# A change to a kernel

A Trainium2 kernel in raw Bass. Each change is traced through the code before it is run; then its result is given, and at the end why.

## The inputs

The reference program's inputs, by name, type and shape:

~~~text
L0_attn_a_batch: float32 [2, 2048, 256]
L0_attn_a_W_qkv: float32 [256, 768]
L0_attn_a_u_qkv: float32 [768]
L0_attn_a_sigma_qkv: float32 [1]
L0_attn_a_W_proj: float32 [256, 256]
L0_attn_a_u_proj: float32 [256]
L0_attn_a_sigma_proj: float32 [1]
L0_attn_b_W1: float32 [256, 256]
L0_attn_b_b1: float32 [256]
L0_attn_b_W2: float32 [16, 256]
L0_attn_b_b2: float32 [16]
L0_attn_b_W3: float32 [16, 256]
L0_attn_b_b3: float32 [16]
L0_attn_b_A: float32 [256, 16]
L0_ffn_gate_w: float32 [8, 256]
L0_ffn_gate_b: float32 [8]
L0_ffn_w1: float32 [8, 256, 256]
L0_ffn_b1: float32 [8, 256]
L0_ffn_w3: float32 [8, 256, 256]
L0_ffn_b3: float32 [8, 256]
L0_ffn_w2: float32 [8, 256, 256]
L0_ffn_b2: float32 [8, 256]
L0_ffn_ws1: float32 [512, 256]
L0_ffn_bs1: float32 [512]
L0_ffn_ws3: float32 [512, 256]
L0_ffn_bs3: float32 [512]
L0_ffn_ws2: float32 [256, 512]
L0_ffn_bs2: float32 [256]
~~~

## The kernel

This version passes the check below. Parts that the changes do not touch are left out, as marked.

~~~python
import concourse.bass as bass
from concourse import mybir
from contextlib import ExitStack
P = 128
B, N, D = 2, 2048, 256
H, HD = 16, 16
KC = D // P
TOK = B * N
CH = 512
TPC = CH // P
NCH = TOK // CH
EXP = 8
# ... lines 13 to 18 left out
HPG = 4
NG = H // HPG
NU = B * NG
QCH = N // CH
KT = N // P
PACK = 3 * HD
MROW = PACK
NPIECE = 3 * NE + 2
ROWS = 64 + MROW + 1
HALF_LD = 14 * 16
STEPS = [(c, j) for c in range(QCH) for j in range(TPC * (c + 1))]
# ... lines 30 to 36 stand in the diff
    for _c in range(_i // TPC + 1):
        _w = min(CH, (_i + 1) * P - _c * CH)
# ... lines 39 to 45 stand in the diff
    lo = total * (k - MAX_FROM) / (MAX_BY - MAX_FROM)
    hi = total * (k + 1 - MAX_FROM) / (MAX_BY - MAX_FROM)
    at, n = 0, []
    for bank, (_, _, w, hb, _) in enumerate(BANKS):
        if lo <= at < hi:
            n.append(bank)
        at += w * hb
    return n
def build(nc, x_in, wqkv_in, uqkv_in, sqkv_in, wproj_in, uproj_in, sproj_in,
          wffn_in, b13_in, b2_in, gb_in, bd_in, out, phases=5):
    f32, f32r, bf16 = mybir.dt.float32, mybir.dt.float32r, mybir.dt.bfloat16
    ALU = mybir.AluOpType
    ACT = mybir.ActivationFunctionType
    AX = mybir.AxisListType
    qk_s = nc.dram_tensor("qk_split", [2, 2 * D, TOK], f32, kind="Internal").ap()
    v_s = nc.dram_tensor("v_ones", [TOK, H * 32], f32, kind="Internal").ap()
    w_s = nc.dram_tensor("w_split", [NPIECE, 2, P, KC * D], f32, kind="Internal").ap()
    ctx = ExitStack()
    with ctx:
        def sb(name, shape, dt=f32, stack=ctx):
            return stack.enter_context(nc.sbuf_tensor(name, shape, dt))
        def sem(name):
            return ctx.enter_context(nc.semaphore(name))
# ... lines 69 to 71 left out
        xt = [[sb(f"xt{p}{h}", [P, KC, CH], f32r, tok) for h in range(2)] for p in range(2)]
        tok.close()
        pr = [sb(f"pr{i}", [P, HPG, CH]) for i in range(2)]
        osb = sb("osb", [P, CH])
        rdb = sb("rdb", [P, CH])
# ... lines 77 to 81 left out
        ones = sb("ones", [P, P])
        ident = sb("ident", [P, P])
        att = ExitStack()
        identb = sb("identb", [P, P], bf16, att)
        mask_qk = sb("mask_qk", [P, P], bf16, att)
        mask_kq = sb("mask_kq", [P, P], bf16, att)
        wph = sb("wph", [P, NG, D], f32r, att)
        wpl = sb("wpl", [P, NG, D], f32r, att)
        wraw = [sb(f"wraw{i}", [P, KC * D], f32r, att) for i in range(2)]
        whi = [sb(f"whi{i}", [P, KC * D], f32r, att) for i in range(2)]
# ... lines 92 to 105 left out
        sg = sb("sg", [P, 2], f32, prj)
        rs = sb("rs", [P, 2], f32, prj)
        sp_in = sb("sp_in", [P, 2], f32, prj)
        scl = sb("scl", [P, 2], f32, prj)
# ... lines 110 to 126 stand in the diff
        w2 = [[sb(f"w2_{e}_{h}", [P, KC, D], f32r, ffn) for h in range(2)] for e in range(NE)]
        wd = [sb(f"wd_{h}", [P, KC, GW], f32r, ffn) for h in range(2)]
        b13 = sb("b13", [P, 2, NE * KC], f32, ffn)
        b2 = sb("b2", [EXP + 1, D], f32, ffn)
# ... lines 131 to 134 left out
        gate_t = sb("gate_t", [EXP + 1, CH], f32, ffn)
# ... lines 136 to 141 left out
        hh = [[sb(f"hh{p}{h}", [P, KC, CH], f32r, hst) for h in range(2)] for p in range(2)]
        sil = [sb(f"sil{p}", [P, CH], f32, hst) for p in range(2)]
        hf = [sb(f"hf{p}", [P, CH], f32, hst) for p in range(2)]
# ... lines 145 to 156 left out
        tr = [ps(f"tr{k}", [P, CH], pa) for k in range(2)]
        pa2 = ExitStack()
        pqk = [ps(f"pqk{m}", [P, CH], pa2) for m in range(4)]
        pv_ = [ps(f"pv{k}", [P, 2, H, HD], pa2) for k in range(2)]
        pa2.close()
        pup = [[ps(f"pup{p}{k}", [P, CH], pa2) for k in range(2)] for p in range(2)]
        py = [ps(f"py{k}", [P, 2, D], pa2) for k in range(2)]
        pa2.close()
        pd = [ps(f"pd{t}", [P, CH], pa2) for t in range(TPC)]
        pa2.close()
        pa.close()
        ps2 = [ps(f"ps2_{k}", [P, 2, CH], pa) for k in range(2)]
        ps1 = [ps(f"ps1_{k}", [P, CH], pa) for k in range(2)]
# ... lines 170 to 176 stand in the diff
        s_tr, s_xhi, s_xlo = sem("s_tr"), sem("s_xhi"), sem("s_xlo")
        s_lg, s_lgd, s_ex, s_gate, s_gt, s_gts = (sem(n) for n in ("s_lg", "s_lgd", "s_ex", "s_gate", "s_gt", "s_gts"))
        s_rt = sem("s_rt")
        s_qk, s_qhi, s_qlo, s_vp, s_ve = (sem(n) for n in ("s_qk", "s_qhi", "s_qlo", "s_vp", "s_ve"))
        s_qout = [sem("s_qout0"), sem("s_qout1")]
        s_ld = [[sem(f"s_ld{p}{h}") for h in range(2)] for p in range(2)]
        s_lv = [sem("s_lv0"), sem("s_lv1")]
# ... lines 184 to 190 stand in the diff
        s_ws = [sem("s_ws0"), sem("s_ws1")]
        s_we = [sem(f"s_we{e}") for e in range(NE)]
        s_wd = sem("s_wd")
        names = ("up_a", "up_b", "silu", "h", "h_hi", "h_lo", "y", "acc")
        F = {ph: {n: sem(f"s_{n}_{ph}") for n in names} for ph in "CE"}
        s_dp, s_dz, s_dab, s_de, s_du, s_dl, s_dr, s_dm, s_dx, s_dbc = (
            sem(n) for n in ("s_dp", "s_dz", "s_dab", "s_de", "s_du", "s_dl", "s_dr", "s_dm", "s_dx", "s_dbc"))
        s_out = sem("s_out")
# ... lines 199 to 201 left out
        def pairs(eng, count, body, peel_last=False):
            turns = count // 2 - (1 if peel_last else 0)
            with eng.Fori(0, turns) as i:
                body(2 * i, 0, False)
                body(2 * i + 1, 1, False)
            if peel_last:
                body(count - 2, 0, False)
                body(count - 1, 1, True)
        def wait_apart(eng, semaphore, value):
            if not isinstance(value, int):
                value = eng.to_reg(value)
            eng.wait_ge(s_const, 1)
            eng.wait_ge(semaphore, value)
        def units(eng, body):
            body(0, 0, True, False)
            with eng.Fori(0, (NU - 2) // 2) as i:
                body(2 * i + 1, 1, False, False)
                body(2 * i + 2, 0, False, False)
            body(NU - 1, 1, False, True)
        @block.sync
        def _(sp):
# ... lines 223 to 227 left out
            sp.dma_start(sp_in[:, 1:2], sproj_in[None, :].to_broadcast([P, 1])).then_inc(s_w, 16)
            wp_v = wproj_in.rearrange("(g h d) n -> h d g n", h=HPG, d=HD)
            sp.wait_ge(s_dconst, 1)
            for h in range(HPG):
# ... lines 232 to 248 stand in the diff
                for r0 in (MROW, 64 + MROW):
                    sp.dma_start(qp[p][r0:r0 + 1, :, t0:t0 + N // 2].bitcast(f32),
                                 kp[p][MROW + 1:MROW + 2, 0:HPG - 1:2, t0:t0 + N // 2].bitcast(f32)).then_inc(s_ld[p][half], 16)
                for base, parts in ((0, (0, 0, 1)), (D, (0, 1, 0))):
                    for s in range(2):
                        for n, hl in enumerate(parts):
                            src = qk_s[hl, bass.ds(g * (HPG * HD) + base, HPG * HD), bass.ds(b * N + t0, N // 2)]
                            src = src.rearrange("(r s f) t -> s f r t", r=2, s=2)[s]
                            r0 = 64 * s + HD * n
                            if base == 0:
                                packed = qp[p][r0:r0 + HD, :, t0:t0 + N // 2]
# ... lines 260 to 301 stand in the diff
                for i in range(2):
                    sp.wait_ge(s_ws[i], 32 * (NPIECE // 2))
                sp.dma_start(b13[:, :, :], b13_in).then_inc(s_ffnc, 16)
                sp.dma_start(b2[:, :], b2_in).then_inc(s_ffnc, 16)
                sp.dma_start(gb[:, :, :], gb_in[None, None, :].to_broadcast([P, TPC, EXP])).then_inc(s_ffnc, 16)
                sp.dma_start(bd[:, :], bd_in[None, :].to_broadcast([P, DW])).then_inc(s_ffnc, 16)
# ... lines 308 to 319 left out
            def emit(c, p, last):
                if phases >= 5:
                    sp.wait_ge(F["E"]["acc"], c * (2 * NE) + 2 * NE + 2)
                sp.dma_start(o_v[bass.ds(c, 1)].rearrange("o p t d -> (o p) t d"), x[:, bass.ds(c * TPC, TPC), :]).then_inc(s_out, 16)
            if phases == 4:
                sp.wait_ge(s_dx, NCH)
            if phases == 3:
                sp.wait_ge(F["C"]["acc"], NCH * 2 * NE + 2)
            if phases == 2:
                sp.wait_ge(s_xa, 2 * QCH * NU)
            pairs(sp, NCH, emit)
            sp.wait_ge(s_out, 16 * NCH)
        @block.gpsimd
        def _(pool):
            pool.memset(mhalf[:, :], -0.5).then_inc(s_const, 1)
            pool.memset(ones[:, :], 1.0).then_inc(s_const, 1)
# ... lines 336 to 344 left out
                               base=0, pattern=[[-1, P]], channel_multiplier=1).then_inc(s_const, 1)
            pool.affine_select(out=mask_kq[:, :], in_=mask_kq[:, :], compare_op=ALU.is_ge, fill=NEG,
                               base=0, pattern=[[1, P]], channel_multiplier=-1).then_inc(s_const, 1)
            def inverse_std(n):
# ... lines 349 to 354 stand in the diff
            pool.tensor_tensor(rs[:, :], sg[:, :], mhalf[:, 0:2], ALU.pow).then_inc(s_sig, 1)
            with pool.Fori(1, NCH) as n:
                inverse_std(n)
            def raw(k, i):
                pool.dma_start(wraw[i][:, :].bitcast(f32), wffn_in[bass.ds(k, 1)].rearrange("o p n -> (o p) n")).then_inc(s_wr[i], 16)
# ... lines 360 to 372 stand in the diff
                pool.tensor_copy(whi[i][:, :], wraw[i][:, :].bitcast(f32)).then_inc(s_wh, 1)
                pool.wait_ge(s_wh, n + 1)
                pool.tensor_tensor(wraw[i][:, :], wraw[i][:, :].bitcast(f32), whi[i][:, :].bitcast(f32),
                                   ALU.subtract).then_inc(s_wl, 1)
                pool.wait_ge(s_wl, n + 1)
                pool.dma_start(w_s[bass.ds(n, 1), 0].rearrange("o p n -> (o p) n"), whi[i][:, :].bitcast(f32)).then_inc(s_ws[i], 16)
                pool.dma_start(w_s[bass.ds(n, 1), 1].rearrange("o p n -> (o p) n"), wraw[i][:, :].bitcast(f32)).then_inc(s_ws[i], 16)
                if not (end and c == QCH - 1):
                    if not (begin and c == 0):
                        pool.wait_ge(s_ws[1 - i], turn * 32 + (32 if i == 1 else 0))
                    raw(n + 1, 1 - i)
            def finish_unit(u, begin, end):
                for c in range(QCH):
                    finish(u, c, begin, end)
# ... lines 387 to 394 stand in the diff
                    finish_unit(u, False, False)
                finish_unit(NU - 1, False, True)
            if phases >= 3:
                with pool.Fori(NCH, NPREP[phases]) as n:
                    inverse_std(n)
        @block.scalar
        def _(act):
# ... lines 402 to 405 left out
            def evacuate(c, p, last):
                if not last:
                    split_high(c + 1, 1 - p)
                if not isinstance(c, int) or c >= 2:
                    act.wait_ge(s_qout[p], c // 2 * 48)
                for m in range(4):
                    act.wait_ge(s_qk, c * 4 + m + 1)
                    act.activation(qst[p][0][:, m, :], pqk[m][:, :], ACT.Copy).then_inc(s_qhi, 1)
                for k in range(2):
                    act.wait_ge(s_vp, c * 2 + k + 1)
                    act.activation(vst[p][:, 2 * k:2 * k + 2, :, 0:HD], pv_[k][:, :, :, :],
                                   ACT.Copy).then_inc(s_ve, 1)
            split_high(0, 0)
            act.wait_ge(s_dconst, 1)
            evacuate(0, 0, False)
            evacuate(1, 1, False)
            with act.Fori(1, NCH // 2 - 1) as i:
# ... lines 423 to 426 left out
            def transposed_max(u, begin):
                if not begin:
                    act.wait_ge(s_m, u * 64)
                act.wait_ge(s_mt, u + 1)
                act.activation(mneg_t[:, :], pp[0:HPG * KT, 0, 0:P], ACT.Copy).then_inc(s_mts, 1)
            def exps(u, p, begin, end):
                for k, (c, j) in enumerate(STEPS):
                    w0 = max(0, j - TPC * c) * P
                    if not (begin and k < PRING):
                        act.wait_ge(s_pv, u * NSTEP + (k - PRING + 1))
                    for r in range(2):
                        act.wait_ge(s_s2, u * (2 * NSTEP) + (2 * k + r + 1))
                        act.activation(pr[k % PRING][:, 2 * r:2 * r + 2, w0:CH], ps2[r][:, :, w0:CH],
                                       ACT.Exp, scale=HD ** -0.5).then_inc(s_ex2, 1)
                    if k == MAX_BY and not end:
                        transposed_max(u + 1, False)
            if phases >= 2:
                for p in range(2):
                    act.wait_ge(s_qout[p], NCH // 2 * 48)
# ... lines 446 to 453 left out
            def experts(S, n0, g0, q0):
                def body(c, p, last):
                    for e in range(NE):
# ... lines 457 to 467 left out
                        if not last:
# ... lines 469 to 473 left out
            def softplus(c, p, last):
# ... lines 475 to 482 left out
            if phases >= 3:
# ... lines 484 to 486 left out
                pairs(act, NCH, experts(F["C"], NCH, 0, 0), peel_last=phases == 3)
            if phases >= 4:
                pairs(act, NCH, softplus, peel_last=phases == 4)
            if phases >= 5:
                gate_exp(NCH + 1)
                pairs(act, NCH, experts(F["E"], 3 * NCH, NCH + 1, NCH), peel_last=True)
        @block.tensor
        def _(pe):
# ... lines 495 to 498 left out
            def transposes(n, begin=False, g=None, q=None):
                pe.wait_ge(s_xn, n + 1)
                if not begin:
# ... lines 502 to 524 left out
            transposes(0, begin=True)
            pe.wait_ge(s_xlo, KC)
            pe.wait_ge(s_sig, 2)
            for n, (k0, k1) in enumerate(((0, KC), (KC, KC + NG))):
                for k in range(k0, k1):
                    mm = pe.matmul(tr[0][:, n:n + 1], ones[:, :], vsq[:, k:k + 1], start=(k == k0), stop=(k == k1 - 1))
# ... lines 531 to 542 left out
            pe.matmul(tr[0][:, 8:10], ones[:, :], u2s[:, 0:2], start=True, stop=True).then_inc(s_sig, 1)
            pe.wait_ge(s_sig, 20)
            def project(c, p, last):
                if not last:
                    transposes(c + 1)
                pe.wait_ge(s_xlo, c * KC + KC)
                for m in range(4):
                    if not isinstance(c, int) or c > 0:
                        pe.wait_ge(s_qlo, c * 4 + (m - 3))
# ... lines 552 to 556 left out
                for t in range(TPC):
                    if t % 2 == 0 and (not isinstance(c, int) or c > 0):
                        pe.wait_ge(s_ve, c * 2 + (t // 2 - 1))
# ... lines 560 to 567 left out
            project(0, 0, False)
            project(1, 1, False)
            with pe.Fori(1, NCH // 2 - 1) as i:
                project(2 * i, 0, False)
# ... lines 572 to 585 stand in the diff
                        mm = pe.matmul(o[:, w - P:w], identb[:, :], mask_qk[:, :], start=False, stop=True)
                mm.then_inc(s_s1, 1)
            def transpose_max(u, wait_free):
                if wait_free is not None:
                    wait_apart(pe, s_xa, wait_free)
                wait_apart(pe, s_pm, u + 1)
                pe.transpose(pp[0:HPG * KT, 0, 0:P], mneg[:, :], ident[:, :]).then_inc(s_mt, 1)
            def scores(u, p, k, r, begin):
                c, j = STEPS[k]
                w0 = max(0, j - TPC * c) * P
                if not (begin and k == 0):
                    pe.wait_ge(s_ex2, u * (2 * NSTEP) + (2 * k + r - 1))
                for s in range(2):
                    h = 2 * r + s
                    mm = pe.matmul(ps2[r][:, s, w0:CH], kp[p][0:ROWS, h, j * P:(j + 1) * P],
                                   qp[p][0:ROWS, h // 2, c * CH + w0:(c + 1) * CH], start=True, stop=j < TPC * c)
                if j >= TPC * c:
                    for s in range(2):
                        mm = pe.matmul(ps2[r][:, s, w0:w0 + P], identb[:, :], mask_kq[:, :], start=False, stop=True)
                mm.then_inc(s_s2, 1)
            def values(u, p, k, begin):
                c, j = STEPS[k]
                w0 = max(0, j - TPC * c) * P
                pe.wait_ge(s_ex2, u * (2 * NSTEP) + (2 * k + 2))
                if j == 0 and not (begin and c == 0):
                    pe.wait_ge(s_oc, u * QCH + c)
                for h in range(HPG):
                    mm = pe.matmul(po[32 * h:32 * h + 32, w0:CH], vt[p][:, j, 32 * h:32 * h + 32],
                                   pr[k % PRING][:, h, w0:CH], start=(j == 0), stop=(j == TPC * c + TPC - 1))
                mm.then_inc(s_pv, 1)
            def project_out(n, g, half, begin, after_max):
                if half == 0:
                    pe.wait_ge(s_al, n + 1)
                if not (begin and half == 0):
                    pe.wait_ge(s_xa, n * 2 + half)
                if after_max is not None:
                    pe.wait_ge(s_mts, after_max)
                for t in range(2):
                    ts = slice((2 * half + t) * P, (2 * half + t + 1) * P)
                    mm = three(pp[:, t, :], ah[:, ts], al[:, ts],
                               wph[:, bass.ds(g, 1), :].rearrange("p g n -> p (g n)"),
                               wpl[:, bass.ds(g, 1), :].rearrange("p g n -> p (g n)"), True, True)
                mm.then_inc(s_pj, 1)
            def unit(u, p, begin, end):
                turn = u // 2
                pe.wait_ge(s_lv[p], turn * 16 + (HPG + 1) * 16)
                pe.wait_ge(s_m, u * 64 + 64)
                def next_max(banks):
                    for bank in banks:
                        if bank == 0:
# ... lines 636 to 642 stand in the diff
                        scores(u, p, k, 0, begin)
                        next_max(banks[0:1])
                        scores(u, p, k, 1, begin)
                        next_max(banks[1:3])
                    if k >= LAG:
                        values(u, p, k - LAG, begin)
                    next_max(banks[3:])
                    if k in (PROJ[3][0], PROJ[3][1]) and not begin:
                        n = u * QCH - 1
                        project_out(n, (u - 1) % NG, PROJ[3].index(k), False, u + 1 if k == PROJ[3][0] else None)
                    for c in range(QCH - 1):
                        if k in PROJ[c]:
                            project_out(u * QCH + c, u % NG, PROJ[c].index(k), begin and c == 0,
                                        u + 1 if begin and c == 0 else None)
                    if k == MAX_BY and not end:
                        transpose_max(u + 1, (u * QCH + QCH - 1) * 2)
# ... lines 659 to 666 stand in the diff
                    project_out(NU * QCH - 1, NG - 1, half, False, None)
            def experts(S, n0, g0, q0, weights):
                def up(c, p, e, k):
                    v = KC * e + k
# ... lines 671 to 674 left out
                    for q, done in enumerate(("up_a", "up_b")):
# ... lines 676 to 678 left out
                        mm.then_inc(S[done], 1)
                def down(c, e):
                    pe.wait_ge(S["h_lo"], c * (2 * NE) + (2 * e + 2))
                    for half in range(2):
                        pe.wait_ge(S["acc"], c * (2 * NE) + (2 * e + half + 1))
                        for t in range(2):
                            ts = slice((2 * half + t) * P, (2 * half + t + 1) * P)
                            if e == EXP:
                                if t == 0 and half == 0:
                                    pe.wait_ge(s_gts, c + (q0 + 1))
                                pe.matmul(py[half][:, t, :], gate_t[:, ts], b2[:, :], start=True, stop=False)
                            for kk in range(KC):
                                mm = three(py[half][:, t, :], hh[e % 2][0][:, kk, ts], hh[e % 2][1][:, kk, ts],
# ... lines 692 to 694 left out
                def body(c, p, last):
                    for e in range(NE):
# ... lines 697 to 702 left out
                        if not last:
# ... lines 704 to 709 left out
            def gate_stage(c, p, last):
# ... lines 711 to 717 left out
                if not last:
                    transposes(c + (2 * NCH + 1), g=NCH + 1, q=NCH)
            if phases >= 3:
                pe.wait_ge(s_wd, 64)
                pe.wait_ge(s_xa, 2 * QCH * NU)
                transposes(NCH)
                logits(NCH, 0)
                pairs(pe, NCH, experts(F["C"], NCH, 0, 0, True), peel_last=phases == 3)
            if phases >= 4:
                pe.wait_ge(F["C"]["acc"], NCH * 2 * NE + 2)
                pairs(pe, NCH, gate_stage, peel_last=phases == 4)
            if phases >= 5:
                pe.wait_ge(s_dx, NCH)
                logits(3 * NCH, 0)
                pairs(pe, NCH, experts(F["E"], 3 * NCH, NCH + 1, NCH, False), peel_last=True)
        @block.vector
        def _(dve):
            def statistics(n, t0):
                for t in range(TPC):
                    i = dve.bn_stats(stats[:, t, :], x[:, bass.ds(t0 + t, 1), :].rearrange("p o d -> p (o d)"))
# ... lines 738 to 744 left out
            def normalise(n, t0):
                dve.wait_ge(s_rstd, n + 1)
                if not isinstance(n, int) or n > 0:
                    dve.wait_ge(s_tr, n * KC)
                for t in range(TPC):
                    i = dve.tensor_scalar(xn[:, t, :], x[:, bass.ds(t0 + t, 1), :].rearrange("p o d -> p (o d)"),
                                          mv[:, t, 0:1], rstd[:, t:t + 1], ALU.subtract, ALU.mult)
                i.then_inc(s_xn, 1)
            def split_low(n, p):
                for k in range(KC):
                    dve.wait_ge(s_xhi, n * KC + k + 1)
                    dve.tensor_tensor(xt[p][1][:, k, :], tr[k][:, :], xt[p][0][:, k, :].bitcast(f32),
                                      ALU.subtract).then_inc(s_xlo, 1)
# ... lines 758 to 760 left out
            def route_logits(g):
# ... lines 762 to 767 left out
                dve.tensor_tensor(lg[:, :, :], lg[:, :, :], over(mx), ALU.subtract).then_inc(s_lgd, 1)
            def route(g):
                at = [2]
                def step(ins):
                    at[0] += 1
                    ins.then_inc(s_rt, 1)
                    dve.wait_ge(s_rt, g * ROUTE + at[0])
                dve.wait_ge(s_ex, g + 1)
                step(dve.tensor_reduce(mx[:, :], sc[:, :, :], AX.X, ALU.add))
                step(dve.reciprocal(mx[:, :], mx[:, :]))
                step(dve.tensor_tensor(sc[:, :, :], sc[:, :, :], over(mx), ALU.mult))
                for src, hot in ((sc, oh), (lg, eq)):
                    step(dve.tensor_reduce(mx[:, :], src[:, :, :], AX.X, ALU.max))
                    step(dve.tensor_tensor(eq[:, :, :], src[:, :, :], over(mx), ALU.is_equal))
                    step(dve.tensor_tensor(eq[:, :, :], eq[:, :, :], rev[:, :, :], ALU.mult))
                    step(dve.tensor_reduce(mx[:, :], eq[:, :, :], AX.X, ALU.max))
                    step(dve.tensor_tensor(hot[:, :, :], eq[:, :, :], over(mx), ALU.is_equal))
                    if hot is oh:
                        step(dve.scalar_tensor_tensor(lg[:, :, :], oh[:, :, :], -2.0, sc[:, :, :], ALU.mult, ALU.add))
                step(dve.tensor_tensor(eq[:, :, :], eq[:, :, :], oh[:, :, :], ALU.add))
                assert at[0] == ROUTE, at[0]
                dve.tensor_tensor(gate[:, :, 0:EXP], sc[:, :, :], eq[:, :, :], ALU.mult).then_inc(s_gate, 1)
            for ph in "CE":
                dve.sem_inc(F[ph]["h"], 2)
                dve.sem_inc(F[ph]["acc"], 2)
                dve.sem_inc(F[ph]["y"], 4)
            dve.memset(wp_raw[:, :, :], 0.0)
# ... lines 795 to 800 stand in the diff
            split_low(0, 0)
            dve.wait_ge(s_w, 9 * 16)
            for k in range(KC):
                dve.tensor_tensor_reduce(out=prod[:, k * 3 * D:(k + 1) * 3 * D], in0=wq_raw[:, k, :], in1=ub[:, 0:3 * D], scale=1.0, scalar=0.0,
                                         op0=ALU.mult, op1=ALU.add, accum_out=vr[:, k:k + 1])
            for k in range(NG):
                i = dve.tensor_tensor_reduce(out=prod[:, KC * 3 * D + k * D:KC * 3 * D + (k + 1) * D], in0=wp_raw[:, k, :], in1=ub[:, 3 * D:4 * D], scale=1.0,
                                             scalar=0.0, op0=ALU.mult, op1=ALU.add, accum_out=vr[:, KC + k:KC + k + 1])
            i.then_inc(s_sig, 1)
            dve.wait_ge(s_sig, 1)
            dve.tensor_tensor(vsq[:, :], vr[:, :], vr[:, :], ALU.mult).then_inc(s_sig, 1)
# ... lines 812 to 814 left out
            dve.tensor_scalar(vn[:, 0:KC], vr[:, 0:KC], rn[:, 0:1], None, ALU.mult)
            dve.tensor_scalar(vn[:, KC:KC + NG], vr[:, KC:KC + NG], rn[:, 1:2], None, ALU.mult).then_inc(s_sig, 1)
# ... lines 817 to 819 left out
            dve.tensor_tensor(u2q[:, :], u2[:, :], u2[:, :], ALU.mult).then_inc(s_sig, 1)
# ... lines 821 to 826 left out
            dve.tensor_tensor(scl[:, :], rs[:, :], sp_in[:, :], ALU.mult).then_inc(s_sig, 1)
            dve.wait_ge(s_sig, 14)
            dve.tensor_scalar(wq_raw[:, :, :], wq_raw[:, :, :], scl[:, 0:1], None, ALU.mult).then_inc(s_sig, 1)
            dve.tensor_scalar(wp_raw[:, :, :], wp_raw[:, :, :], scl[:, 1:2], None, ALU.mult).then_inc(s_sig, 1)
# ... lines 831 to 834 left out
            dve.tensor_tensor(wq_hl[1][:, :, :], wq_raw[:, :, :], wq_hl[0][:, :, :].bitcast(f32),
                              ALU.subtract).then_inc(s_sig, 1)
            dve.tensor_tensor(wpl[:, :, :], wp_raw[:, :, :], wph[:, :, :].bitcast(f32), ALU.subtract).then_inc(s_sig, 1)
            dve.wait_ge(s_xr, (NCH - 1) * 16)
            def low_parts(c, p, last):
                if not last:
                    statistics(c + 1, (c + 1) * TPC)
                    normalise(c + 1, (c + 1) * TPC)
                    split_low(c + 1, 1 - p)
                for m in range(4):
                    dve.wait_ge(s_qhi, c * 4 + m + 1)
# ... lines 846 to 855 stand in the diff
                    dve.wait_ge(s_mt, u)
# ... lines 857 to 871 stand in the diff
                dve.tensor_tensor(xs, xs, pp[:, :, :], ALU.add).then_inc(s_xa, 1)
            def unit(u, p, begin, end):
# ... lines 874 to 880 stand in the diff
                        n, v = u * QCH - 1, u - 1
                        add_out(n, v // NG * KT + (QCH - 1) * TPC, PROJ[3].index(k))
# ... lines 883 to 903 stand in the diff
                def body(c, p, last):
                    nt = (c + 1) % NCH * TPC
                    n, g = c + (n0 + 1), c + (g0 + 1)
                    def add_expert(e):
                        for half in range(2):
                            dve.wait_ge(S["y"], c * (2 * NE) + (2 * e + half + 5))
                            for t in range(2):
                                tile = 2 * half + t
                                xs = x[:, bass.ds(c * TPC + tile, 1), :].rearrange("p o d -> p (o d)")
                                i = dve.scalar_tensor_tensor(xs, py[half][:, t, :], gate[:, tile, e:e + 1], xs,
                                                             ALU.mult, ALU.add)
                            i.then_inc(S["acc"], 1)
                    for e in range(NE):
                        for k in range(KC):
# ... lines 918 to 920 left out
                            dve.scalar_tensor_tensor(hf[k][:, :], pup[k][1][:, :], b13[:, 1, v:v + 1], sil[k][:, :],
                                                     ALU.add, ALU.mult).then_inc(S["h"], 1)
                            dve.wait_ge(S["h_hi"], c * (2 * NE) + (v + 1))
                            dve.tensor_tensor(hh[e % 2][1][:, k, :], hf[k][:, :], hh[e % 2][0][:, k, :].bitcast(f32),
                                              ALU.subtract).then_inc(S["h_lo"], 1)
                        if e > 0:
                            add_expert(e - 1)
                        if not last:
# ... lines 929 to 937 left out
                    if not last:
                        route(g)
                return body
            def gate_stage(c, p, last):
# ... lines 942 to 947 left out
                if not last:
                    statistics(n, nt)
                dve.tensor_tensor(bcp[:, :, :], zt[:, :, D:D + NST], zt[:, :, D + NST:DW], ALU.mult).then_inc(s_dbc, 1)
# ... lines 951 to 955 left out
                dve.scalar_tensor_tensor(e1[:, :, :], u1[:, :, :], 1.0, e1[:, :, :], ALU.subtract,
                                         ALU.subtract).then_inc(s_dr, 1)
                dve.wait_ge(s_dr, c * 4 + 1)
                dve.wait_ge(s_dl, c + 1)
                dve.tensor_tensor(l1[:, :, :], l1[:, :, :], e1[:, :, :], ALU.subtract).then_inc(s_dr, 1)
# ... lines 961 to 963 left out
                dve.tensor_tensor(l1[:, :, :], l1[:, :, :], xn[:, :, :], ALU.mult).then_inc(s_dr, 1)
                dve.wait_ge(s_dr, c * 4 + 4)
                dve.wait_ge(s_dbc, c * 2 + 2)
                for t in range(TPC):
                    xs = x[:, bass.ds(c * TPC + t, 1), :].rearrange("p o d -> p (o d)")
                    i = dve.scalar_tensor_tensor(xs, l1[:, t, :], bcs[:, t:t + 1], xs, ALU.mult, ALU.add)
                i.then_inc(s_dx, 1)
                if not last:
                    normalise(n, nt)
                    split_low(n, 1 - p)
            if phases >= 3:
                dve.wait_ge(s_wd, 64)
                dve.wait_ge(s_ffnc, 64)
# ... lines 977 to 983 stand in the diff
                route_logits(0)
                route(0)
                pairs(dve, NCH, experts(F["C"], NCH, 0), peel_last=phases == 3)
            if phases >= 4:
                pairs(dve, NCH, gate_stage, peel_last=phases == 4)
            if phases >= 5:
                route_logits(NCH + 1)
                route(NCH + 1)
                pairs(dve, NCH, experts(F["E"], 3 * NCH, NCH + 1), peel_last=True)
_KINDS = ["x_in", "wqkv_in", "uqkv_in", "sqkv_in", "wproj_in", "uproj_in", "sproj_in",
          "wffn_in", "b13_in", "b2_in", "gb_in", "bd_in"]
def kernel(**inputs):
# ... lines 996 to 1025 left out
    args.append(nc.dram_tensor("x_out", (B, N, D), mybir.dt.float32, kind="ExternalOutput").ap())
    build(nc, *args)
    return run_bass_kernel_spmd(nc, [feeds], core_ids=[0]).results[0]["x_out"]
~~~

## The check

Each version is built for the chip and then run in the instruction-level simulator with its race detector on. The run must end, and the outputs must be finite and agree with the reference within bounds. A version can fail by a data race, a semaphore race, a deadlock, NaN or inf, wrong values, a read of memory that it has not written, or a refusal by the build. The simulator fills memory that was never written with NaN and refuses most reads of bytes that still belong to an earlier tile.

## Change 1, to the kernel above

~~~diff
--- before.py
+++ after.py
@@ -30,7 +30,8 @@
 NSTEP = len(STEPS)
 LAG = 2
 PRING = 4
-PROJ = ((9, 10), (17, 18), (29, 30), (3, 4))
+RECIP, SPREAD = 2, 4
+PROJ = ((12, 13), (20, 21), (32, 33), (7, 8))
 NPREP = {3: 2 * NCH, 4: 3 * NCH, 5: 4 * NCH}
 MAXES = []
 for _i in range(KT):
@@ -39,7 +40,7 @@
         MAXES.append((_i, _c, _w, CH // _w))
 NBANK = sum(HPG // hb for _, _, _, hb in MAXES)
 EARLY = NSTEP - TPC * (QCH // 2)
-MAX_FROM, MAX_BY = 3, NSTEP - 5
+MAX_FROM, MAX_BY = 0, NSTEP - 2
 BANKS = [(i, c, w, hb, n) for i, c, w, hb in MAXES for n in range(HPG // hb)]
 def max_slot(k):
     total = sum(w * hb for _, _, w, hb, _ in BANKS)
@@ -110,17 +111,19 @@
         qst = [[sb(f"qst{p}{h}", [P, 4, CH], f32r, prj) for h in range(2)] for p in range(2)]
         vst = [sb(f"vst{p}", [P, TPC, H, 32], f32, prj) for p in range(2)]
         prj.close()
-        qp = [sb(f"qp{p}", [P, 2, N], f32r, att) for p in range(2)]
-        kp = [sb(f"kp{p}", [P, HPG, N], f32r, att) for p in range(2)]
+        qp1 = sb("qp1", [P, 2, N], f32r, att)
+        kp1 = sb("kp1", [P, HPG, N], f32r, att)
         vt = [sb(f"vt{p}", [P, KT, HPG * 32], f32, att) for p in range(2)]
         pr += [sb(f"pr{i}", [P, HPG, CH], f32, att) for i in range(2, PRING)]
+        rden = sb("rden", [P, CH], f32, att)
+        ah = sb("ah", [P, CH], f32r, att)
+        al = sb("al", [P, CH], f32r, att)
+        qp = [sb("qp0", [P, 2, N], f32r, att), qp1]
+        kp = [sb("kp0", [P, HPG, N], f32r, att), kp1]
         part = [sb(f"part{p}", [P, HPG, KT, QCH], f32, att) for p in range(2)]
         mneg = sb("mneg", [P, HPG * KT], f32, att)
         mneg_t = sb("mneg_t", [HPG * KT, P], f32r, att)
-        rden = sb("rden", [P, CH], f32, att)
-        af = rden
-        ah = sb("ah", [P, CH], f32r, att)
-        al = sb("al", [P, CH], f32r, att)
+        dsum = sb("dsum", [P, HPG * CH // P], f32, att)
         att.close()
         ffn = ExitStack()
         w13 = [[sb(f"w13_{e}_{h}", [P, 2, KC, D], f32r, ffn) for h in range(2)] for e in range(NE)]
@@ -170,7 +173,9 @@
         po = ps("po", [P, CH], pa)
         pp = ps("pp", [P, 2, D], pa)
         pa.close()
+        every = [ps1[0], ps1[1]] + [ps2[k][:, i, :] for k in range(2) for i in range(2)]
         s_x0, s_xr, s_w, s_ffnc = sem("s_x0"), sem("s_xr"), sem("s_w"), sem("s_ffnc")
+        s_zero = [sem("s_zero0"), sem("s_zero1")]
         s_const, s_dconst = sem("s_const"), sem("s_dconst")
         s_sig = sem("s_sig")
         s_stats, s_aggr, s_var, s_rstd, s_xn = (sem(n) for n in ("s_stats", "s_aggr", "s_var", "s_rstd", "s_xn"))
@@ -184,7 +189,7 @@
         s_m = sem("s_m")
         s_s1, s_mx, s_pm, s_mt, s_mts = (sem(n) for n in ("s_s1", "s_mx", "s_pm", "s_mt", "s_mts"))
         s_s2, s_ex2, s_pv = sem("s_s2"), sem("s_ex2"), sem("s_pv")
-        s_oc, s_rd, s_sh, s_am, s_ah, s_al = (sem(n) for n in ("s_oc", "s_rd", "s_sh", "s_am", "s_ah", "s_al"))
+        s_oc, s_dg, s_rd, s_rg, s_sh, s_am, s_ah, s_al = (sem(n) for n in ("s_oc", "s_dg", "s_rd", "s_rg", "s_sh", "s_am", "s_ah", "s_al"))
         s_pj, s_xa = sem("s_pj"), sem("s_xa")
         s_wr = [sem("s_wr0"), sem("s_wr1")]
         s_wh, s_wl = sem("s_wh"), sem("s_wl")
@@ -232,17 +237,11 @@
                 sp.dma_start(wp_raw[32 * h:32 * h + HD, :, :], wp_v[h]).then_inc(s_w, 16)
             for c in range(1, NCH):
                 sp.dma_start(x[:, c * TPC:(c + 1) * TPC, :], x_v[c]).then_inc(s_xr, 16)
-            def store(c, p, last):
-                sp.wait_ge(s_qlo, c * 4 + 4)
-                for h in range(2):
-                    sp.dma_start(qk_s[h, :, bass.ds(c * CH, CH)].rearrange("(m p) t -> p m t", p=P),
-                                 qst[p][h][:, :, :].bitcast(f32)).then_inc(s_qout[p], 16)
-                sp.wait_ge(s_ve, c * 2 + 2)
-                sp.dma_start(v_s[bass.ds(c * CH, CH), :].rearrange("(t p) n -> p t n", p=P),
-                             vst[p][:, :, :, :].rearrange("p t h w -> p t (h w)")).then_inc(s_qout[p], 16)
-            pairs(sp, NCH, store)
-            for p in range(2):
-                sp.wait_ge(s_qout[p], NCH // 2 * 48)
+            def key_ones(p):
+                for h in range(HPG):
+                    r0 = 64 * (h % 2) + MROW
+                    sp.dma_start(kp[p][r0:r0 + 1, h, :].rearrange("o (i q) -> o i q", q=P).bitcast(f32),
+                                 ones[0:KT, :]).then_inc(s_lv[p], 16)
             def load(u, p, half):
                 b, g = u // NG, u % NG
                 t0 = half * (N // 2)
@@ -260,42 +259,82 @@
                             else:
                                 packed = kp[p][r0:r0 + HD, s:HPG:2, t0:t0 + N // 2]
                             sp.dma_start(packed.bitcast(f32), src).then_inc(s_ld[p][half], 16)
+            def store(c, p, last):
+                sp.wait_ge(s_qlo, c * 4 + 4)
+                for h in range(2):
+                    sp.dma_start(qk_s[h, :, bass.ds(c * CH, CH)].rearrange("(m p) t -> p m t", p=P),
+                                 qst[p][h][:, :, :].bitcast(f32)).then_inc(s_qout[p], 16)
+                sp.wait_ge(s_ve, c * 2 + 2)
+                sp.dma_start(v_s[bass.ds(c * CH, CH), :].rearrange("(t p) n -> p t n", p=P),
+                             vst[p][:, :, :, :].rearrange("p t h w -> p t (h w)")).then_inc(s_qout[p], 16)
+            with sp.Fori(0, NCH // 4) as i:
+                store(2 * i, 0, False)
+                store(2 * i + 1, 1, False)
+            for p in range(2):
+                sp.wait_ge(s_qout[p], NCH // 4 * 48)
+            if phases >= 2:
+                sp.wait_ge(s_zero[0], 2)
+                key_ones(0)
+                for half in range(2):
+                    load(0, 0, half)
+            with sp.Fori(NCH // 4, NCH // 2) as i:
+                store(2 * i, 0, False)
+                store(2 * i + 1, 1, False)
+            for p in range(2):
+                sp.wait_ge(s_qout[p], NCH // 2 * 48)
             def load_values(u, p):
                 b, g = u // NG, u % NG
                 src = v_s[bass.ds(b * N, N), bass.ds(g * (HPG * 32), HPG * 32)]
                 sp.dma_start(vt[p][:, :, :], src.rearrange("(j p) n -> p j n", p=P)).then_inc(s_lv[p], 16)
-            def reload(u, p):
-                sp.wait_ge(s_s2, (u - 2) * (2 * NSTEP) + 2 * EARLY)
-                load(u, p, 0)
-                sp.wait_ge(s_pv, (u - 1) * NSTEP)
-                load(u, p, 1)
-                load_values(u, p)
             def max_rows(u, p):
                 sp.wait_ge(s_mts, u + 1)
                 for h in range(HPG):
                     r0 = 64 * (h % 2) + MROW
                     sp.dma_start(qp[p][r0:r0 + 1, h // 2, :].rearrange("o (i q) -> o i q", q=P).bitcast(f32),
                                  mneg_t[KT * h:KT * (h + 1), :].bitcast(f32)).then_inc(s_m, 16)
+            def sums_out(n):
+                sp.wait_ge(s_oc, n + 1)
+                for h in range(HPG):
+                    sp.dma_start(dsum[32 * h:32 * h + 32, :], osb[32 * h + HD:32 * h + HD + 1, :].rearrange(
+                        "o (s t) -> o s t", s=32)).then_inc(s_dg, 16)
+            def sums_back(n):
+                sp.wait_ge(s_rd, n + 1)
+                if not isinstance(n, int) or n > 0:
+                    sp.wait_ge(s_sh, n)
+                for h in range(HPG):
+                    sp.dma_start(rden[32 * h:32 * h + 1, :].rearrange("o (s t) -> o s t", s=32),
+                                 dsum[32 * h:32 * h + 32, :]).then_inc(s_rg, 16)
+            def unit_moves(u, p):
+                more = not isinstance(u, int) or u < NU - 2
+                for c in range(QCH - 1):
+                    sums_out(u * QCH + c)
+                    sums_back(u * QCH + c)
+                if more:
+                    sp.wait_ge(s_s2, u * (2 * NSTEP) + 2 * EARLY)
+                    load(u + 2, p, 0)
+                if not isinstance(u, int) or u < NU - 1:
+                    max_rows(u + 1, 1 - p)
+                sums_out(u * QCH + QCH - 1)
+                if more:
+                    load(u + 2, p, 1)
+                sums_back(u * QCH + QCH - 1)
+                if more:
+                    load_values(u + 2, p)
             if phases >= 2:
-                sp.wait_ge(s_dconst, 4)
-                for p in range(2):
-                    for h in range(HPG):
-                        r0 = 64 * (h % 2) + MROW
-                        sp.dma_start(kp[p][r0:r0 + 1, h, :].rearrange("o (i q) -> o i q", q=P).bitcast(f32),
-                                     ones[0:KT, :]).then_inc(s_lv[p], 16)
-                for half in range(2):
-                    load(0, 0, half)
                 load_values(0, 0)
+                sp.wait_ge(s_zero[1], 2)
+                key_ones(1)
                 for half in range(2):
                     load(1, 1, half)
                 load_values(1, 1)
                 max_rows(0, 0)
-                with sp.Fori(0, (NU - 2) // 2) as i:
-                    max_rows(2 * i + 1, 1)
-                    reload(2 * i + 2, 0)
-                    max_rows(2 * i + 2, 0)
-                    reload(2 * i + 3, 1)
-                max_rows(NU - 1, 1)
+                unit_moves(0, 0)
+                with sp.Fori(0, (NU - 4) // 2) as i:
+                    unit_moves(2 * i + 1, 1)
+                    unit_moves(2 * i + 2, 0)
+                unit_moves(NU - 3, 1)
+                unit_moves(NU - 2, 0)
+                unit_moves(NU - 1, 1)
             if phases >= 3:
                 sp.wait_ge(s_pv, NU * NSTEP)
                 sp.wait_ge(s_xa, 2 * QCH * NU)
@@ -349,6 +388,7 @@
                 pool.wait_ge(s_var, n + 1)
                 pool.tensor_tensor(rstd[:, :], vare[:, :], mhalf[:, :], ALU.pow).then_inc(s_rstd, 1)
             inverse_std(0)
+            pool.memset(kp[0][:, :, :].bitcast(f32), 0.0).then_inc(s_zero[0], 1)
             pool.wait_ge(s_sig, 4)
             pool.tensor_tensor(rn[:, :], nrm[:, :], mhalf[:, 0:2], ALU.pow).then_inc(s_sig, 1)
             pool.wait_ge(s_sig, 12)
@@ -360,13 +400,13 @@
             def finish(u, c, begin, end):
                 n = u * QCH + c
                 pool.wait_ge(s_sh, n + 1)
-                pool.tensor_tensor(af[:, :], osb[:, :], rdb[:, :], ALU.mult).then_inc(s_am, 1)
+                pool.tensor_tensor(rdb[:, :], osb[:, :], rdb[:, :], ALU.mult).then_inc(s_am, 1)
                 if not (begin and c == 0):
                     wait_apart(pool, s_pj, n * 2)
                 wait_apart(pool, s_am, n + 1)
-                pool.tensor_copy(ah[:, :], af[:, :]).then_inc(s_ah, 1)
+                pool.tensor_copy(ah[:, :], rdb[:, :]).then_inc(s_ah, 1)
                 pool.wait_ge(s_ah, n + 1)
-                pool.tensor_tensor(al[:, :], af[:, :], ah[:, :].bitcast(f32), ALU.subtract).then_inc(s_al, 1)
+                pool.tensor_tensor(al[:, :], rdb[:, :], ah[:, :].bitcast(f32), ALU.subtract).then_inc(s_al, 1)
                 i = c % 2
                 turn = u * (QCH // 2) + c // 2
                 wait_apart(pool, s_wr[i], turn * 16 + 16)
@@ -387,8 +427,7 @@
             if phases >= 2:
                 for p in range(2):
                     pool.wait_ge(s_qout[p], NCH // 2 * 48)
-                for p in range(2):
-                    pool.memset(kp[p][:, :, :].bitcast(f32), 0.0).then_inc(s_dconst, 1)
+                pool.memset(kp[1][:, :, :].bitcast(f32), 0.0).then_inc(s_zero[1], 1)
                 raw(0, 0)
                 finish_unit(0, True, False)
                 with pool.Fori(1, NU - 1) as u:
@@ -572,14 +611,14 @@
                 project(2 * i + 1, 1, False)
             project(NCH - 2, 0, False)
             project(NCH - 1, 1, True)
-            def max_scores(u, p, bank, begin):
+            def max_scores(u, p, bank, begin, banks):
                 i, cc, w, hb, n = BANKS[bank]
-                if not (begin and bank < 2):
-                    pe.wait_ge(s_mx, u * NBANK + (bank - 1))
+                if not (begin and bank < len(banks)):
+                    pe.wait_ge(s_mx, u * NBANK + (bank - len(banks) + 1))
                 diag = cc == i // TPC
                 for q in range(hb):
                     h = n * hb + q
-                    o = ps1[bank % 2][:, q * w:(q + 1) * w]
+                    o = banks[bank % len(banks)][:, q * w:(q + 1) * w]
                     mm = pe.matmul(o, qp[p][0:ROWS, h // 2, i * P:(i + 1) * P], kp[p][0:ROWS, h, cc * CH:cc * CH + w],
                                    start=True, stop=not diag)
                     if diag:
@@ -636,7 +675,7 @@
                             pe.wait_ge(s_ld[1 - p][0], (u + 1) // 2 * HALF_LD + HALF_LD)
                         if BANKS[bank][0] == KT // 2 and BANKS[bank][1] == 0 and BANKS[bank][4] == 0:
                             pe.wait_ge(s_ld[1 - p][1], (u + 1) // 2 * HALF_LD + HALF_LD)
-                        max_scores(u + 1, 1 - p, bank, False)
+                        max_scores(u + 1, 1 - p, bank, False, ps1)
                 for k in range(NSTEP + LAG):
                     banks = max_slot(k) if not end and k < NSTEP else []
                     if k < NSTEP:
@@ -659,8 +698,10 @@
             if phases >= 2:
                 pe.wait_ge(s_ld[0][0], HALF_LD)
                 pe.wait_ge(s_ld[0][1], HALF_LD)
+                pe.wait_ge(s_qlo, NCH * 4)
+                pe.wait_ge(s_ve, NCH * 2)
                 for bank in range(NBANK):
-                    max_scores(0, 0, bank, True)
+                    max_scores(0, 0, bank, True, every)
                 transpose_max(0, None)
                 units(pe, unit)
                 for half in range(2):
@@ -795,6 +836,10 @@
             for p in range(2):
                 i = dve.memset(vst[p][:, :, :, :], 1.0)
             i.then_inc(s_dconst, 1)
+            dve.memset(qp[0][:, :, :].bitcast(f32), 0.0).then_inc(s_zero[0], 1)
+            for p in range(2):
+                i = dve.memset(part[p][:, :, :, :], 3e38)
+            i.then_inc(s_dconst, 1)
             dve.wait_ge(s_x0, 16)
             statistics(0, 0)
             normalise(0, 0)
@@ -846,10 +891,10 @@
                     dve.tensor_tensor(qst[p][1][:, m, :], pqk[m][:, :], qst[p][0][:, m, :].bitcast(f32),
                                       ALU.subtract).then_inc(s_qlo, 1)
             pairs(dve, NCH, low_parts, peel_last=True)
-            def take_max(u, p, bank):
+            def take_max(u, p, bank, banks):
                 i, cc, w, hb, n = BANKS[bank]
                 dve.wait_ge(s_s1, u * NBANK + (bank + 1))
-                dve.tensor_reduce(part[p][:, n * hb:(n + 1) * hb, i, cc], ps1[bank % 2][:, 0:hb * w].rearrange("p (h w) -> p h w", w=w),
+                dve.tensor_reduce(part[p][:, n * hb:(n + 1) * hb, i, cc], banks[bank % len(banks)][:, 0:hb * w].rearrange("p (h w) -> p h w", w=w),
                                   AX.X, ALU.max, negate=True).then_inc(s_mx, 1)
             def join_max(u, p, begin):
                 if not begin:
@@ -857,15 +902,19 @@
                 dve.wait_ge(s_mx, u * NBANK + NBANK)
                 dve.tensor_reduce(mneg[:, :], part[p][:, :, :, :].rearrange("p h i c -> p (h i) c"),
                                   AX.X, ALU.min).then_inc(s_pm, 1)
-            def reciprocals(n, done, begin):
+            def take_outputs(n, done, begin):
                 dve.wait_ge(s_pv, done)
                 if not begin:
-                    dve.wait_ge(s_al, n)
+                    dve.wait_ge(s_am, n)
                 dve.tensor_copy(osb[:, :], po[:, :]).then_inc(s_oc, 1)
-                dve.wait_ge(s_oc, n + 1)
-                dve.reciprocal(rden[:, :], osb[:, :]).then_inc(s_rd, 1)
-                wait_apart(dve, s_rd, n + 1)
-                dve.stream_shuffle(rdb[:, :], rden[:, :], [HD + i % HD for i in range(32)]).then_inc(s_sh, 1)
+            def reciprocals(n):
+                dve.wait_ge(s_dg, n * (HPG * 16) + HPG * 16)
+                dve.reciprocal(dsum[:, :], dsum[:, :]).then_inc(s_rd, 1)
+            def spread(n, begin):
+                if not begin:
+                    wait_apart(dve, s_al, n)
+                wait_apart(dve, s_rg, n * (HPG * 16) + HPG * 16)
+                dve.stream_shuffle(rdb[:, :], rden[:, :], [0] * 32).then_inc(s_sh, 1)
             def add_out(n, t0, half):
                 dve.wait_ge(s_pj, n * 2 + (half + 1))
                 xs = x[:, bass.ds(t0 + 2 * half, 2), :]
@@ -874,7 +923,7 @@
                 for k in range(NSTEP + LAG):
                     if not end and k < NSTEP:
                         for bank in max_slot(k):
-                            take_max(u + 1, 1 - p, bank)
+                            take_max(u + 1, 1 - p, bank, ps1)
                     if k == MAX_BY - 1 and not end:
                         join_max(u + 1, 1 - p, False)
                     if k in PROJ[3] and not begin:
@@ -883,21 +932,33 @@
                     for c in range(QCH - 1):
                         if k in PROJ[c]:
                             add_out(u * QCH + c, u // NG * KT + c * TPC, PROJ[c].index(k))
-                    if k >= LAG and STEPS[k - LAG][1] == TPC * (STEPS[k - LAG][0] + 1) - 1:
-                        c = STEPS[k - LAG][0]
-                        reciprocals(u * QCH + c, u * NSTEP + (k - LAG + 1), begin and c == 0)
+                    for c in range(QCH):
+                        at = TPC * (c + 1) * (c + 2) // 2 - 1 + LAG
+                        n = u * QCH + c
+                        if k == at:
+                            take_outputs(n, u * NSTEP + (at - LAG + 1), begin and c == 0)
+                        if k == at + RECIP:
+                            reciprocals(n)
+                        if k == at + SPREAD:
+                            spread(n, begin and c == 0)
+                    if k == RECIP - 1 and not begin:
+                        reciprocals(u * QCH - 1)
+                    if k == SPREAD - 1 and not begin:
+                        spread(u * QCH - 1, False)
             if phases >= 2:
-                for p in range(2):
-                    dve.wait_ge(s_qout[p], NCH // 2 * 48)
-                for p in range(2):
-                    dve.memset(qp[p][:, :, :].bitcast(f32), 0.0)
-                    i = dve.memset(part[p][:, :, :, :], 3e38)
-                i.then_inc(s_dconst, 1)
-                dve.wait_ge(s_dconst, 4)
+                dve.wait_ge(s_dconst, 2)
                 for bank in range(NBANK):
-                    take_max(0, 0, bank)
+                    if bank == NBANK // 4:
+                        for p in range(2):
+                            dve.wait_ge(s_qout[p], NCH // 2 * 48)
+                        dve.memset(qp[1][:, :, :].bitcast(f32), 0.0).then_inc(s_zero[1], 1)
+                        dve.memset(rden[:, :], 1.0).then_inc(s_dconst, 1)
+                    take_max(0, 0, bank, every)
                 join_max(0, 0, True)
+                dve.wait_ge(s_dconst, 3)
                 units(dve, unit)
+                reciprocals(NU * QCH - 1)
+                spread(NU * QCH - 1, False)
                 for half in range(2):
                     add_out(NU * QCH - 1, (NU - 1) // NG * KT + (QCH - 1) * TPC, half)
             def experts(S, n0, g0):
@@ -977,7 +1038,7 @@
                 for e in range(EXP):
                     dve.memset(rev[:, :, e], float(EXP - e))
                 dve.memset(gate[:, :, EXP:NE], 1.0).then_inc(s_dconst, 1)
-                dve.wait_ge(s_dconst, 5)
+                dve.wait_ge(s_dconst, 4)
                 statistics(NCH, 0)
                 normalise(NCH, 0)
                 split_low(NCH, 0)
~~~

### Trace

1. Hunks in order.
- Constants: `RECIP, SPREAD = 2, 4`, a later `PROJ`, `MAX_FROM, MAX_BY = 0, NSTEP - 2`.
- SBUF: `qp[0]` and `kp[0]` move behind `al`; `rden` becomes its own tile; `dsum` is new; `af` is gone.
- PSUM and semaphores: list `every` of six banks; `s_zero`, `s_dg`, `s_rg`.
- Sync: stores in two halves with `load(0, 0, half)` between; `reload` becomes `unit_moves`; `sums_out` and `sums_back` are new.
- Pool: early memset of `kp[0]`, late one of `kp[1]`; the product is formed in `rdb`.
- Tensor: `max_scores` takes a bank list; waits on `s_qlo` and `s_ve`.
- Vector: early memsets of `qp[0]` and `part`; `reciprocals` splits into `take_outputs`, `reciprocals` and `spread`; `s_dconst` recounted.

2. Do the early memsets of `qp[0]`, `kp[0]` and `part` hit live projection tiles? The `prj` stack's declarations are partly left out, but uses give sizes: `wq_raw` 6144 bytes, `wq_hl` 12288, `wp_raw` 4096, `ub` 4096, `prod` 10240, `qst` 32768, `vst` 16384, in all 86016, plus columns of a few floats. After `prj.close()` come `qp1` 16384, `kp1` 32768, `vt` 16384, two `pr` 16384, and `rden`, `ah`, `al` 6144: 88064. So `qp0` begins 2048 bytes past that sum, more than the small visible columns ([P, 2] and [P, 6]) take. The exact list is unseen; the printed sizes show no overlap. Growth of the `att` stack's total is 64 bytes for `dsum`.

3. `s_zero[0]` receives one from Pool and one from Vector; sync waits for 2, the sum. `ones` is also read by `key_ones(0)`; Pool wrote it earlier, and each Pool core serves its queue in order, so the `kp[0]` memset's completion implies it. `s_zero[1]` has the same two producers.

4. Early load. `Fori(0, NCH // 4)` is trips 0 and 1: chunks 0 to 3, tokens 0 to 2047, batch 0. The wait is `NCH // 4 * 48` = 96 for each parity, two chunks of three DMAs. `load(0, 0, half)` reads b=0 only; later stores write columns 2048 and up. No DRAM overlap. The second loop runs i=2,3, chunks 4 to 7, and the final wait is 192.

5. `max_scores(0, ...)` reads row `MROW` of `kp[0]`, filled by `key_ones(0)`, while only `s_ld` is waited on. `key_ones` and `load` go out on one sync queue, with outer dims of 16, so all 16 engines take part. The Trainium skill's DMA page states that the semaphore write is strongly ordered and lands after every earlier write from that engine. The full `HALF_LD` count therefore covers those rows too.

6. PSUM reuse. `ps2`, `ps1`, `po`, `pp` lie over `tr`, `pqk`, `pv_`. `s_ld[0]` may now be met before chunk 7 is evacuated. The new lines `pe.wait_ge(s_qlo, NCH * 4)` and `pe.wait_ge(s_ve, NCH * 2)` wait for the last reads of `pqk` and `pv_`; `tr` was covered by `s_xlo` in `project`. With six banks, bank 6 waits for `s_mx` >= 1, the release of bank 0. Vector uses the same `bank % len(banks)`. Unit 0's scores use `ps2` only after `s_m` >= 64, which needs `join_max`.

7. Can Vector's stop at `bank == NBANK // 4` for `s_qout` deadlock? All Vector low parts precede it, and sync's second stores need only `s_qlo`, `s_ve`. PE may stand six banks ahead, which blocks nobody. After that `qp[1]` and `rden` are memset over dead `prj` bytes. Counts of `s_dconst`: `vst` 1, `part` 2, `rden` 3, gate 4; Vector's waits are 2, 3, 4. They agree.

8. New denominator path. `po` rows 32h+16 hold the sums. `sums_out` sends 512 floats to `dsum[32 * h:32 * h + 32, :]`, 32 by 16; four heads fill all 128 rows, so the reciprocal reads nothing unwritten. `sums_back` writes row 32h of `rden`; the other rows are 1.0 from the memset. `[0] * 32` spreads each quadrant's lane 0. The differing ranks [32,16] and [1,32,16] have equal counts, as in `max_rows`; both are DMAs within SBUF.

9. Reuse hazards along that path.
- `osb`: `take_outputs(n)` waits `s_am` n for Pool's read; the DMA read of n-1 ended before `reciprocals(n-1)` passed `s_dg`.
- `dsum`: `sums_out(n+1)` follows `s_oc` n+2, which Vector gives only after `spread(n)` has waited `s_rg` in full.
- `rden`: `sums_back(n)` waits `s_sh` n.
- `rdb`: `spread(n)` waits `s_al` n, after Pool's last read. Pool's in-place product is fenced by `s_am`.

Each DMA count is reached in full before the next group is issued, so no wait can be met by a later group.

10. Schedule on Vector: `at` is 5, 13, 25, 41. Reciprocals come at 7, 15, 27 and next unit's 1; spreads at 9, 17, 29 and 3; projections at 12, 20, 32 and 7. `take_outputs` at `at` waits u*40+(at-1), which PE reaches in the same k by `values(k - LAG)`. At PE's k=7, `s_al` 4u depends on the spread at k=3, before Vector needs anything later from PE.

11. Sync order in `unit_moves(u)`. After chunk 2's return (k=29), `load(u + 2, p, 0)` waits u*80+64, scores through k=31. Steps 24 to 31 are chunk 3 with j=0..7, so the first half of `kp[p]` is finished. `max_rows(u + 1)` needs the transpose at k=38, which needs `join_max` at k=37 and `s_xa` 2(4u+3), met by k=33. None needs sync's later work. `load(u + 2, p, 1)` follows `s_oc` 4u+4, hence all of unit u's values and scores. `load_values` follows that as well.

12. Trips: unit 0, then loop 1,2 and 3,4, then 5, 6, 7. Loads are for u+2 = 2..7 and `max_rows` for 1..7; nothing missing or repeated. `s_lv[0]`: 64+16=80 for unit 0, 96 for unit 2.

13. `max_slot` with range 0 to 38: at k=37 the upper bound is `total`, so every bank is placed, and `join_max` at 37 follows `take_max`. PE at k=0 needs `s_ld` for u+1, issued in `unit_moves(u - 1)` without anything from unit u. Half 1 is issued after k=41 of u-1.

14. End. After `units`, Vector does chunk 31's `reciprocals` and `spread`; sync's unit 7 serves both DMAs; Pool and PE finish, and `s_xa` 64 gates the FFN overlay.

15. Weighing. No fault follows from the printed lines. The riskiest new access is the early first-unit max into banks that still held projections, closed by `pe.wait_ge(s_qlo, NCH * 4)` with `pe.wait_ge(s_ve, NCH * 2)`; next is the early `qp[0]` memset, whose placement rests partly on unseen declarations. The forecast is a pass.

Verdict before the run: it passes the check (chance of passing: 84 in 100).

### Result

The version passed the check.

## Why change 1 passed

A near version failed with a semaphore race:

~~~text
SemaphoreRace: The program ends on core 0 but no engine of the core is ordered after these semaphore increments. Wait for each on core 0 before the program ends (a plain Pool drain also waits for Pool's own DMAs):
  semaphore $131 s_ld00: SP (I-587) (incremented it to 912), SP (I-588) (incremented it to 928), SP (I-607) (incremented it to 944), 10 more, and last SP (I-650) (incremented it to 1120)
  semaphore $132 s_ld01: SP (I-663) (incremented it to 912), SP (I-664) (incremented it to 928), SP (I-671) (incremented it to 944), 10 more, and last SP (I-710) (incremented it to 1120)
~~~

From that version to this one (the hunks that bear on the fault; 2 others are left out):

~~~diff
--- before.py
+++ after.py
@@ -305,18 +305,20 @@
                     sp.dma_start(rden[32 * h:32 * h + 1, :].rearrange("o (s t) -> o s t", s=32),
                                  dsum[32 * h:32 * h + 32, :]).then_inc(s_rg, 16)
-            def unit_moves(u, p, end):
+            def unit_moves(u, p):
+                more = not isinstance(u, int) or u < NU - 2
                 for c in range(QCH - 1):
                     sums_out(u * QCH + c)
                     sums_back(u * QCH + c)
-                if not end:
+                if more:
                     sp.wait_ge(s_s2, u * (2 * NSTEP) + 2 * EARLY)
-                    load((u + 2) % NU, p, 0)
+                    load(u + 2, p, 0)
+                if not isinstance(u, int) or u < NU - 1:
                     max_rows(u + 1, 1 - p)
                 sums_out(u * QCH + QCH - 1)
-                if not end:
-                    load((u + 2) % NU, p, 1)
+                if more:
+                    load(u + 2, p, 1)
                 sums_back(u * QCH + QCH - 1)
-                if not end:
-                    load_values((u + 2) % NU, p)
+                if more:
+                    load_values(u + 2, p)
             if phases >= 2:
                 load_values(0, 0)
@@ -327,9 +329,11 @@
                 load_values(1, 1)
                 max_rows(0, 0)
-                unit_moves(0, 0, False)
-                with sp.Fori(0, (NU - 2) // 2) as i:
-                    unit_moves(2 * i + 1, 1, False)
-                    unit_moves(2 * i + 2, 0, False)
-                unit_moves(NU - 1, 1, True)
+                unit_moves(0, 0)
+                with sp.Fori(0, (NU - 4) // 2) as i:
+                    unit_moves(2 * i + 1, 1)
+                    unit_moves(2 * i + 2, 0)
+                unit_moves(NU - 3, 1)
+                unit_moves(NU - 2, 0)
+                unit_moves(NU - 1, 1)
             if phases >= 3:
                 sp.wait_ge(s_pv, NU * NSTEP)
~~~

The riskiest bookkeeping is which units sync loads ahead. `more = not isinstance(u, int) or u < NU - 2` and the calls peeled after `sp.Fori(0, (NU - 4) // 2)` keep it right. The loop covers units 1 to 4, unit 5 loads unit 7, and units 6 and 7 load nothing.

Each half of `qp[0]`/`kp[0]` is then loaded four times (units 0, 2, 4, 6), so `s_ld[0][half]` ends at 4 × 224 = 896. PE waits for exactly that in unit 5: `(u + 1) // 2 * HALF_LD + HALF_LD` is 3 × 224 + 224.

The near version let unit 6 run `load((u + 2) % NU, p, 0)`, a fifth load that wraps to unit 0. Its 14 increments per half are those the message names, 912 to 1120 on `s_ld00` and `s_ld01`. No engine waits past 896. Parity 1 has no extra load and is not named.

The wrapped `load_values` would also exceed the last `s_lv[0]` wait (144 against 128). The message does not list it, and the printed text does not explain why.

The near version's message reports only the semaphores.

On a chip. No chip run of this version is shown, and a pass in the simulator leaves that open.

The trace in hindsight. The forecast was right. Step 12 decided it: loads for units 2 to 7, none repeated. It did not compare the final `s_ld` count, 896, with the last wait.

Step 5 is false in "all 16 engines take part". The two row copies of each half have a slowest dimension of 2, hence k = 2. The other 12 of the 14 have 16, so its conclusion stands.

Step 7 is false in "need only `s_qlo`, `s_ve`". On sync's queue the second stores also stand behind `s_qout` at 96 and `s_zero[0]` at 2, both supplied earlier.

Step 2 rests on left-out `prj` declarations. The pass settles that doubt for the simulator.

To carry over. When a prefetch two units ahead is moved into a per-unit helper, count the loads at the last two units and compare each semaphore's final value with the largest value any engine waits for.
